# Recurrent-scan attention layers, then a gated feed-forward with codebook weights

A Trainium2 kernel in raw Bass, and a series of changes to it. Each change is traced through the code, then its result is given.

The kernel runs `ITEMS = L * NC` items, sixteen for four layers of four 512-token chunks, through a norm, a decaying scan, a mixing matmul and a small feed-forward that update `h`. It then projects and normalizes sixteen token tiles, and finally runs a gated feed-forward whose weights are chosen from a codebook, most of the gate and up weights by one-hot matmuls. The item loop is a software pipeline: in one step t the tensor, scalar and vector engines work between them on items t + 1, t, t - 1, t - 2 and t - 3. PSUM banks are shared between stages: `bank[0]` holds `mixed` and `back`, while `bank[1]` and `bank[2]` hold the variances and `spread`. Only counting semaphores order the engines, so each overwrite of a bank must wait, directly or through other counts, for the count that its last reader raises.

## The inputs

The reference program's inputs, by name, type and shape:

~~~text
L0_attn_x: float32 [1, 2048, 512]
L0_attn_Win: float32 [64, 512]
L0_attn_bin: float32 [64]
L0_attn_ln1_w: float32 [4, 64]
L0_attn_ln1_b: float32 [4, 64]
L0_attn_phz_re: float32 [4, 64]
L0_attn_phz_im: float32 [4, 64]
L0_attn_lc_re: float32 [4, 64]
L0_attn_lc_im: float32 [4, 64]
L0_attn_sc_lin: float32 [4, 64]
L0_attn_ln2_w: float32 [4, 64]
L0_attn_ln2_b: float32 [4, 64]
L0_attn_W1: float32 [4, 256, 64]
L0_attn_b1: float32 [4, 256]
L0_attn_W2: float32 [4, 64, 256]
L0_attn_b2: float32 [4, 64]
L0_attn_lnl_w: float32 [64]
L0_attn_lnl_b: float32 [64]
L0_attn_Wout: float32 [512, 64]
L0_attn_bout: float32 [512]
L0_ffn_codebook: float32 [8192, 8]
L0_ffn_idx_gate: int32 [1376, 64]
L0_ffn_idx_up: int32 [1376, 64]
L0_ffn_idx_down: int32 [512, 172]
~~~

## The kernel

This version passes the check below. Parts that the changes do not touch are left out, as marked.

~~~python
from contextlib import ExitStack
import numpy as np
import concourse.bass as bass
from concourse import mybir
F32 = mybir.dt.float32
F32R = mybir.dt.float32r
I32 = mybir.dt.int32
U16 = mybir.dt.uint16
ALU = mybir.AluOpType
ACT = mybir.ActivationFunctionType
P = 128
EPS = 1e-5
TINY = 1e-30
LN1_W, LN1_B, SC_LIN, LN2_W, LN2_B, B2, PHZ_RE, PHZ_IM, LC_RE, LC_IM, B1 = range(11)
PER_LAYER = 12
COS_C, SIN_C, DECAY, STATE0, B1P, B2C = 12, 13, 14, 15, 16, 18
LAYER_COLS = 19
def build(nc, a, out):
    L, D = a["L0_attn_ln1_w"].shape
    T, V = a["L0_attn_x"].shape[1:]
    FF = a["L0_attn_W1"].shape[1]
    CB, CS = a["L0_ffn_codebook"].shape
    INNER = a["L0_ffn_idx_gate"].shape[0]
    C = 512
    NC = T // C
    NT = T // P
    TPC = C // P
    KT = V // P
    FK = FF // P
    FULL = INNER // P
    REST = INNER - FULL * P
    TILES = FULL + 1
    JG = V // CS
    JD = P // CS
    JP = 2 * JG
    QUADS = JP // 4
    UNIT = QUADS // 2
    TURNS, PARTS = 4, 4
    BOTH = (0, 5)
    POOLED = sorted([2 * k + 1 for k in range(FULL)] + [2 * k for k in BOTH])
    UP_AFTER = (0, 0, 4, 7, 13, 17, 20, 24, 25, 26, 30, 33)
    def place_of(unit):
        return unit // 2 if unit % 2 else FULL + BOTH.index(unit // 2)
    def turns_of(unit):
        return range(1, TURNS) if unit in POOLED else range(TURNS)
    ORDER = [(unit, turn, part) for unit in range(2 * TILES) for turn in turns_of(unit) for part in range(PARTS)]
    ALL_QUADS = len(ORDER)
    LOW = 512
    LT = LOW // P
    HIGH = CB // LOW
    NL = L * PER_LAYER
    LNL_W, LNL_B, BIN, ROWS = NL, NL + 1, NL + 2, NL + 3
    ITEMS = L * NC
    WRING = 4
    BCS = 5
    RING = 3
    UPS = 2
    LEAD = 4
    IRING = RING + 1
    SUB = 32
    CHOSEN = 5
    EARLY = 8
    AHEAD_QUADS = sum(unit < 2 for unit, _, _ in ORDER) + LEAD
    ODD_SHARES = 5
    FIRST_SHARES = 9
    AHEAD_STEPS = range(9, 17)
    TURN_DOWN = (4, 3)
    TURN_LAST = 20
    REFILL = 12
    FIRST_DOWN = 13
    def shares_of(k):
        return FIRST_SHARES if k == 0 else ODD_SHARES if k % 2 and k < FULL - 1 else len(quads_of(k)) // NC
    def chunk_at(k, slot):
        c, share = divmod(slot, shares_of(k))
        return c + (1 if k == 0 else 0), share
    def last_of(k):
        return NC + 1 if k % 2 and k < FULL - 1 else NC
    def turn_slot(k):
        return TURN_LAST if k == FULL - 1 else TURN_DOWN[k % 2]
    def quads_in(t):
        slots = AHEAD_QUADS - EARLY
        return range(EARLY + -(-t * slots // ITEMS), EARLY + -(-(t + 1) * slots // ITEMS))
    def cand_of(quad):
        return quad % 3 if quad < AHEAD_QUADS else (quad - AHEAD_QUADS) % 3
    def cand_freed_by(quad):
        return max((q for q in range(quad) if cand_of(q) == cand_of(quad)), default=-1)
    def quads_of(k):
        first, last = (min(ALL_QUADS, sum(unit < 2 * n + 2 for unit, _, _ in ORDER) + LEAD) for n in (k, k + 1))
        return range(first, last)
    def unit_of(quad):
        return ORDER[quad][0]
    def round_of(quad):
        return quad // PARTS
    def rounds_through(unit):
        return sum(len(turns_of(u)) for u in range(unit + 1))
    def ends_round(quad):
        return quad % PARTS == PARTS - 1
    def ends_unit(quad):
        return 0 <= quad and ends_round(quad) and ORDER[quad][1] == TURNS - 1
    def rows_in(unit):
        return P if unit // 2 < FULL else REST
    def width(quad):
        return rows_in(unit_of(quad))
# ... lines 104 to 108 left out
    parts = nc.dram_tensor("index_parts", (FULL, QUADS, 2, 4, P), U16).ap()
    parts_rest = nc.dram_tensor("index_parts_rest", (QUADS, 2, 4, REST), U16).ap()
    with ctx:
        def sb(name, shape, dt=F32, where=ctx):
            return where.enter_context(nc.sbuf_tensor(name, shape, dt))
        def sem(name):
            return ctx.enter_context(nc.semaphore(name))
        bank = [ctx.enter_context(nc.psum_tensor(f"bank{i}", [P, 512], F32)) for i in range(5)]
        cand = [ctx.enter_context(nc.psum_tensor(f"cand{i}", [P, 512], F32)) for i in range(3)]
# ... lines 118 to 137 left out
        with setup_ctx, attn_ctx:
            def st(name, shape, dt=F32):
                return sb(name, shape, dt, setup_ctx)
            def at(name, shape, dt=F32):
                return sb(name, shape, dt, attn_ctx)
            xt = [st(f"xt{b}", [P, KT, C]) for b in range(2)]
# ... lines 144 to 158 left out
            win_in = st("win_in", [D, V])
            wout_in = st("wout_in", [P, KT, D])
            wint = st("wint", [P, KT, P])
            bout_row = st("bout_row", [1, V])
            w1t = at("w1t", [P, L, P])
            w2t = at("w2t", [P, L, FK, P])
            turn = at("turn", [P, L, P])
            mix = at("mix", [P, L, P])
            tab = at("tab", [P, L, C])
            work = at("work", [P, 13, C])
            h = at("h", [P, T])
            state = at("state", [P, 1])
            woutt = at("woutt", [D + 1, V])
            cols = at("cols", [P, L, LAYER_COLS])
            stats_in = at("stats_in", [P, NT, 6])
            last_cols = at("last_cols", [P, 4])
            mean_p = at("mean_p", [P, P])
            centre = at("centre", [P, P])
        sq1, rs1, xn, y, u, g, d = (work[:, n, :] for n in range(7))
        sq2 = [work[:, 7 + b, :] for b in range(2)]
        rs2, g2 = work[:, 9, :], work[:, 10, :]
        ff = work[:, 11:13, :]
        hn = [work[0:D + 1, 3 + b, :] for b in range(2)]
        tmp, tabq = work[:, 5:9, :], work[:, 9:13, :]
        stats_out = chosen[0][:, 0:6 * NT].rearrange("p (t s) -> p t s", s=6)
        high_i, low_i = (b[:, :, :].bitcast(I32) for b in (idx_high, idx_low))
        raw = work[:, 1:4, :].rearrange("p n c -> p (n c)")[:, 0:TILES * JP].rearrange("p (k j) -> p k j", k=TILES).bitcast(I32)
        x1t_hi, x1t_lo = [], []
        for c in range(NC):
# ... lines 188 to 195 left out
        def act_of(k):
            return (act_hi[:, k % 2, :], act_lo[:, k % 2, :]) if k < FULL else act_rest
        def wd_of(k):
            return wd[k % 2] if k < FULL else wd_rest
        sem_names = """consts_made masks_made iotas_made eps_made means_made centre_made
            first_index_in index_in index_down_in index_up_kept idx_cleared first_split idx_split rows_in x_in0 x_in1 x_in2 x_in3 w_in bout_in book_in
# ... lines 202 to 210 left out
        ROW_DMAS = 10 + FK + 3
# ... lines 212 to 227 left out
            def parts_out(k):
                sp.wait_ge(s["parts_kept"], k + 1)
                whole, nw = (parts[k], P) if k < FULL else (parts_rest, REST)
                for m in range(2):
                    sp.dma_start(whole[:, m, :, :], parts_t[k % 3][:, m, 0:nw]).then_inc(s[f"parts_out{k % 3}"], 16)
# ... lines 233 to 281 left out
        def _(pool):
# ... lines 283 to 304 left out
            def gather_up(n):
                pool.wait_ge(s["index_up_kept"], 2 if POOLED[n] >= 2 else 1)
                if n >= UPS:
                    pool.wait_ge(s["summed"], rounds_through(POOLED[n - UPS]))
# ... lines 309 to 330 left out
        def _(act):
            def load_x(c):
                act.dma_start(x[:, c * TPC:(c + 1) * TPC, :], x_in[:, c * TPC:(c + 1) * TPC, :]).then_inc(s[f"x_in{c}"], 16)
            load_x(0)
            act.dma_start(win_in[:, :], a["L0_attn_Win"]).then_inc(s["w_in"], 16)
# ... lines 336 to 339 left out
            for c in range(1, NC):
                load_x(c)
            def root(dst, src):
                return act.activation(dst, src, ACT.Abs_reciprocal_sqrt, bias=eps[0:dst.shape[0], :])
            def keep_parts(k, src):
# ... lines 345 to 356 left out
            def keep_w(n, dst, src):
                act.wait_ge(s["turned_w"], n)
                act.activation(dst, src, ACT.Copy).then_inc(s["w_kept"], 1)
            def keep_h(c, src):
                act.wait_ge(s["h_sum"], c + 1)
                act.activation(h[:, c * C:(c + 1) * C], src[:, :], ACT.Identity, bias=last_cols[:, 3:4]).then_inc(s["h_begun"], 1)
            def keep_picked(unit):
                nw = rows_in(unit)
                act.wait_ge(s["summed"], rounds_through(unit))
                if unit >= WRING:
                    act.wait_ge(s["up_made"], NC * ((unit - WRING) // 2 + 1))
                act.activation(w[unit % WRING][:, 0, :, 0:nw], bank[3 + unit % 2][:, 0:KT * nw].rearrange("p (q n) -> p q n", q=KT), ACT.Copy
                               ).then_inc(s["picked_hi"], 1)
            def square1(i):
                if i < NC:
                    act.wait_ge(s["h_begun"], i + 1)
                else:
                    act.wait_ge(s["h_made"], i - NC + 1)
                if i:
                    act.wait_ge(s["var1"], i)
                c = i % NC
                act.activation(sq1, h[:, c * C:(c + 1) * C], ACT.Square).then_inc(s["sq1_made"], 1)
            keep_parts(0, bank[0])
            keep_x(0, bank[1])
# ... lines 381 to 408 left out
            def normalize(t, shifted, signal):
                act.wait_ge(s["shift_made"], shifted)
                act.activation(x[:, t, :], x[:, t, :], ACT.Identity, bias=shift[:, t:t + 1], scale=rstd[:, t:t + 1]).then_inc(s[signal], 1)
            def keep_x1(t):
                act.wait_ge(s["x1_turned"], t + 1)
                act.activation(x1t_hi[t // TPC][:, :, (t % TPC) * P:(t % TPC + 1) * P],
                               turned_x1[t % 2][:, :].rearrange("p (k n) -> p k n", k=KT), ACT.Copy).then_inc(s["x1_hi"], 1)
            def square2(i):
                c = i % NC
                act.wait_ge(s["h_mid"], i + 1)
                if i >= 2:
                    act.wait_ge(s["var2"], i - 1)
                act.activation(sq2[i % 2], h[:, c * C:(c + 1) * C], ACT.Square).then_inc(s["sq2_made"], 1)
            def root1(i):
                act.wait_ge(s["var1"], i + 1)
                if i:
                    act.wait_ge(s["normed1"], min(i, ITEMS))
                if i > ITEMS:
                    act.wait_ge(s["hn_made"], i - ITEMS)
                root(rs1, bank[1][:, :]).then_inc(s["rs1_made"], 1)
            def root2(i):
                act.wait_ge(s["var2"], i + 1)
                if i:
                    act.wait_ge(s["normed2"], i)
                root(rs2, bank[2][:, :]).then_inc(s["rs2_made"], 1)
            def silus(i):
                lay = cols[:, i // NC, :]
                act.wait_ge(s["spread"], i + 1)
                if i:
                    act.wait_ge(s["ff_back"], i)
                for k in range(FK):
                    done = act.activation(ff[:, k, :], bank[1 + k][:, :], ACT.Silu, bias=lay[:, B1P + k:B1P + k + 1])
                done.then_inc(s["ff_made"], 1)
            kept = 0
            for t in range(ITEMS):
                root1(t)
                if t >= 2:
                    root2(t - 2)
                lay = cols[:, t // NC, :]
                act.wait_ge(s["normed1"], t + 1)
                if t:
                    act.wait_ge(s["scanned"], t)
                act.activation(y, xn, ACT.Silu, bias=lay[:, LN1_B:LN1_B + 1], scale=lay[:, LN1_W:LN1_W + 1]).then_inc(s["silu_made"], 1)
                if t:
                    square2(t - 1)
                if t >= 2:
                    silus(t - 2)
                square1(t + 1)
                act.preload_act_table(ACT.Abs_reciprocal_sqrt)
                while kept < unit_of(quads_in(t)[0]):
                    keep_picked(kept)
                    kept += 1
            root1(ITEMS)
            root2(ITEMS - 2)
            square2(ITEMS - 1)
            silus(ITEMS - 2)
            square1(ITEMS + 1)
            root1(ITEMS + 1)
            root2(ITEMS - 1)
            for n in range(NT + 2):
                if n == 2:
                    silus(ITEMS - 1)
                    square1(ITEMS + 2)
                if n == 4:
                    root1(ITEMS + 2)
                if n == 5:
                    square1(ITEMS + 3)
                if n == 7:
                    root1(ITEMS + 3)
                if n >= 2:
                    keep_x1(n - 2)
                if 1 <= n <= NT:
                    normalize(n - 1, n, "x1_made")
                if n < NT:
                    act.wait_ge(s["aggregated"], n + 1)
                    root(rstd[:, n:n + 1], mv[:, n, 1:2]).then_inc(s["rstd_made"], 1)
            def down_hi(k, n):
                act.wait_ge(s["turned_down"], k + 1)
                act.activation(wd_of(k)[0:n, 0, :], bank[2][0:n, :], ACT.Copy).then_inc(s["w_hi"], 1)
            def silu(k, n, c):
                done = NC * k + c
                act.wait_ge(s["gate_made"], done + 1)
                if done >= 2:
                    act.wait_ge(s["act_lo_made"], done - 1)
                act.activation(prod[0:n, c % 2, :], bank[0][0:n, :], ACT.Silu).then_inc(s["gate_silu"], 1)
            silu(0, P, 0)
            def product_hi(k, n, c):
                act.wait_ge(s["product"], NC * k + c + 1)
                act.activation(act_of(k)[0][0:n, c * C:(c + 1) * C], prod[0:n, c % 2, :], ACT.Copy).then_inc(s["act_hi_made"], 1)
            for k in range(FULL):
                shares = shares_of(k)
                quads = quads_of(k)
                for slot, quad in enumerate(quads):
                    c, share = chunk_at(k, slot)
                    if c < NC and share == shares // 2:
# ... lines 504 to 514 left out
            def out_roots(tiles, n, measured):
                act.wait_ge(s["aggregated"], NT + measured)
                tiles = slice(tiles, tiles + n)
                root(rstd[:, tiles], mv[:, tiles, 1:2].rearrange("p t o -> p (t o)")).then_inc(s["rstd_made"], 1)
            def out_chunk(c):
                out_roots(c * TPC, TPC, (c + 1) * TPC)
                for t in range(c * TPC, (c + 1) * TPC):
                    normalize(t, NT + c + 1, "out_normed")
            for c in range(NC):
                silu(FULL, REST, c)
                product_hi(FULL, REST, c)
                if c == 0:
                    down_hi(FULL, REST)
                if c >= 2:
                    out_chunk(c - 2)
            out_chunk(NC - 2)
            for n in range(TPC):
                t = (NC - 1) * TPC + n
                out_roots(t, 1, t + 1)
                normalize(t, NT + NC + n, "out_normed")
        @block.tensor
        def _(pe):
            def mm(dst, lhs, rhs, start=True, stop=True):
                return pe.matmul(dst, lhs, rhs, start=start, stop=stop)
            def exact3(dst, wt, v, start, stop):
                mm(dst, wt[0], v[0], start, False)
                mm(dst, wt[0], v[1], False, False)
                return mm(dst, wt[1], v[0], False, stop)
            def turn_parts(k, dst):
                for m, part in enumerate((idx_low, idx_high)):
                    done = pe.transpose(dst[0:JP, m * P:(m + 1) * P], part[:, k, :], ident[:, :])
                done.then_inc(s["parts_turned"], 1)
            def turn_x(t, dst):
                if t % TPC == 0:
                    pe.wait_ge(s[f"x_in{t // TPC}"], 16)
                for k in range(KT):
                    done = pe.transpose(dst[:, k * P:(k + 1) * P], x[:, t, k * P:(k + 1) * P], ident[:, :])
                done.then_inc(s["turned_x"], 1)
            def h_in(c, dst):
                pe.wait_ge(s["x_kept"], (c + 1) * TPC)
                for k in range(KT):
                    done = mm(dst[:, :], wint[:, k, :], xt[c % 2][:, k, :], k == 0, k == KT - 1)
                done.then_inc(s["h_sum"], 1)
            def candidates(quad):
                nw = 4 * width(quad)
                pe.wait_ge(s["one_hot_made"], quad + 1)
                if cand_freed_by(quad) >= 0:
                    pe.wait_ge(s["chosen_made"], cand_freed_by(quad) + 1)
                if quad == AHEAD_QUADS:
                    pe.wait_ge(s["x_added"], NT - 1)
                elif quad == AHEAD_QUADS + 1:
                    pe.wait_ge(s["x1_lo"], NT - 1)
                elif quad == AHEAD_QUADS + 2:
                    pe.wait_ge(s["x1_lo"], NT)
                for m in range(2):
                    for q in range(LT):
                        done = mm(cand[cand_of(quad)][:, 0:nw], book[m][:, q, :], one_hot[quad % 2][:, q, 0:nw],
                                  m == 0 and q == 0, m == 1 and q == LT - 1)
                done.then_inc(s["candidates"], 1)
            def add_up(quad):
                if not ends_round(quad):
                    return
                unit, turn, _ = ORDER[quad]
                first, nw = turn == turns_of(unit)[0], 4 * width(quad)
                sums = bank[3 + unit % 2]
                pe.wait_ge(s["chosen_made"], quad + 1)
                if unit >= 2 and first:
                    pe.wait_ge(s["picked_lo"], unit - 1)
                if unit in POOLED and turn == TURNS - 1:
                    turn_up(unit)
                for part in range(PARTS):
                    done = mm(sums[part * SUB:(part + 1) * SUB, 0:nw], adder[:, SUB - CS - CS * turn:2 * SUB - CS - CS * turn],
                              chosen[(quad + 1 - PARTS + part) % CHOSEN][:, 0:nw], first, turn == TURNS - 1)
                done.then_inc(s["summed"], 1)
# ... lines 589 to 636 left out
            for l in range(L):
                mm(bank[0][:, 8 + l:9 + l], centre[0:D, :], cols[0:D, l, B2:B2 + 1])
            mm(bank[0][:, 12:13], centre[0:D, :], last_cols[0:D, 2:3]).then_inc(s["sums_made"], 1)
            pe.wait_ge(s["w_kept"], 6)
            mm(bank[1][0:1, :], last_cols[0:D, 1:2], woutt[0:D, :]).then_inc(s["bout_sum"], 1)
            pe.wait_ge(s["b1_made"], 1)
            h_in(0, bank[2])
# ... lines 644 to 694 left out
            def turn_x1(tile):
                pe.wait_ge(s["x1_made"], tile + 1)
                if tile >= 2:
                    pe.wait_ge(s["x1_lo"], tile - 1)
                else:
                    pe.wait_ge(s["chosen_made"], AHEAD_QUADS)
                for k in range(KT):
                    done = pe.transpose(turned_x1[tile % 2][:, k * P:(k + 1) * P], x[:, tile, k * P:(k + 1) * P], ident[:, :])
                done.then_inc(s["x1_turned"], 1)
            def project(tile):
                c = tile // TPC
                pe.wait_ge(s["hn_made"], c + 1)
                if tile >= 2:
                    pe.wait_ge(s["x_added"], tile - 1)
                elif tile:
                    pe.wait_ge(s["picked_lo"], 2)
                else:
                    pe.wait_ge(s["chosen_made"], AHEAD_QUADS)
                mm(projected[tile % 2][:, :], hn[c % 2][:, (tile % TPC) * P:(tile % TPC + 1) * P], woutt[:, :]
                   ).then_inc(s["attn_out"], 1)
            def mixed(i):
                pe.wait_ge(s["damped"], i + 1)
                if i >= 3:
                    pe.wait_ge(s["h_made"], i - 2)
                mm(bank[0][:, :], mix[:, i // NC, :], d).then_inc(s["mixed"], 1)
            def variance1(i):
                pe.wait_ge(s["sq1_made"], i + 1)
                if i >= 3:
                    pe.wait_ge(s["ff_made"], min(ITEMS, i - 2))
                if i > ITEMS:
                    pe.wait_ge(s["rs1_made"], i)
                mm(bank[1][:, :], mean_p[0:D, :], sq1[0:D, :]).then_inc(s["var1"], 1)
            def variance2(i):
                t = i + 2
                pe.wait_ge(s["sq2_made"], i + 1)
                if t < ITEMS and t % NC:
                    pe.wait_ge(s["state_kept"], t // NC * (NC - 1) + t % NC)
                if i:
                    pe.wait_ge(s["ff_made"], i)
                mm(bank[2][:, :], mean_p[D:P, :], sq2[i % 2][D:P, :]).then_inc(s["var2"], 1)
            def back(i):
                pe.wait_ge(s["ff_made"], i + 1)
                pe.wait_ge(s["h_mid"], min(ITEMS, i + 3))
                if i:
                    pe.wait_ge(s["h_made"], i)
                for k in range(FK):
                    done = mm(bank[0][:, :], w2t[:, i // NC, k, :], ff[:, k, :], k == 0, k == FK - 1)
                done.then_inc(s["ff_back"], 1)
            def spread(i):
                pe.wait_ge(s["normed2"], i + 1)
                pe.wait_ge(s["rs1_made"], min(ITEMS + 2, i + 3))
                pe.wait_ge(s["rs2_made"], i + 1)
                for k in range(FK):
                    half = slice(k * D, (k + 1) * D)
                    done = mm(bank[1 + k][:, :], w1t[half, i // NC, :], g2[half, :])
                done.then_inc(s["spread"], 1)
            for t in range(ITEMS):
                quads = quads_in(t)
                if t % NC:
                    pe.wait_ge(s["scanned"], t)
                    if t >= 3:
                        pe.wait_ge(s["ff_made"], t - 2)
                    mm(bank[2][:, 0:1], turn[:, t // NC, :], g[:, C - 1:C]).then_inc(s["rotated"], 1)
                if t:
                    mixed(t - 1)
                variance1(t)
                if t >= 2:
                    variance2(t - 2)
                if t >= 3:
                    back(t - 3)
                candidates(quads[0])
                if t >= 2:
                    spread(t - 2)
                for quad in quads[1:]:
                    candidates(quad)
                for quad in quads:
                    add_up(quad - 1)
            def turn_down(k, n):
                if k % 2 or k == FULL:
                    pe.wait_ge(s["w_lo"], k)
                elif k:
                    pe.wait_ge(s["down_added"], NT * (k // 2))
                else:
                    pe.wait_ge(s["ff_made"], ITEMS)
                pe.wait_ge(s[f"down_in{k % RING}"], 16 * KT * (k // RING * JD + n // CS))
                for q in range(KT):
                    done = pe.transpose(bank[2][0:n, q * P:(q + 1) * P], stage_down[k % RING][:, q, 0:n], ident[:, :])
                done.then_inc(s["turned_down"], 1)
            def hidden(k, n, c, share, shares):
                done = NC * k + c
                count = 2 * KT * 3
                for m in range(share * count // shares, (share + 1) * count // shares):
                    is_up, (q, part) = m // (KT * 3), divmod(m % (KT * 3), 3)
                    first, last = m % (KT * 3) == 0, m % (KT * 3) == KT * 3 - 1
                    wt = w[(2 * k + is_up) % WRING]
                    dst, made, seen = (1, "up_made", "product") if is_up else (0, "gate_made", "gate_silu")
                    if c == 0 and first:
                        pe.wait_ge(s["picked_lo"], 2 * k + is_up + 1)
                    if m == 0 and k == 0:
                        pe.wait_ge(s["x1_lo"], (c + 1) * TPC)
                    if first and done:
                        pe.wait_ge(s[seen], done)
                    if first and not done:
                        pe.wait_ge(s["h_made"], ITEMS)
                        pe.wait_ge(s["rs1_made"], ITEMS + NC)
                    now = mm(bank[dst][0:n, :], wt[:, part // 2, q, 0:n], (x1t_hi, x1t_lo, x1t_hi)[part][c][:, q, :], first, last)
                    if last:
                        now.then_inc(s[made], 1)
            mixed(ITEMS - 1)
            variance1(ITEMS)
            variance2(ITEMS - 2)
            back(ITEMS - 3)
            project(0)
            spread(ITEMS - 2)
            project(1)
            variance1(ITEMS + 1)
            variance2(ITEMS - 1)
            back(ITEMS - 2)
            for n in range(1, NT + 1):
                if n == 3:
                    variance1(ITEMS + 2)
                    back(ITEMS - 1)
                if n == 6:
                    variance1(ITEMS + 3)
                if n + 1 < NT:
                    project(n + 1)
                if n == 1:
                    spread(ITEMS - 1)
                if n in AHEAD_STEPS:
                    hidden(0, P, 0, n - AHEAD_STEPS[0], len(AHEAD_STEPS))
                turn_x1(n - 1)
            def down(k, tiles, t, banks):
                i = (k - 1) // 2
                if t == 0:
                    pe.wait_ge(s["w_lo"], k + 1)
                if t % TPC == 0:
                    pe.wait_ge(s["act_hi_made"], NC * k + t // TPC + 1)
                    pe.wait_ge(s["act_lo_made"], NC * k + t // TPC + 1)
                if t >= len(banks):
                    pe.wait_ge(s["down_added"], NT * i + t + 1 - len(banks))
                tok = slice(t * P, (t + 1) * P)
                for m, tile in enumerate(tiles):
                    n = P if tile < FULL else REST
                    hi, lo = act_of(tile)
                    done = exact3(banks[t % len(banks)], (hi[0:n, tok], lo[0:n, tok]),
                                  (wd_of(tile)[0:n, 0, :], wd_of(tile)[0:n, 1, :]), m == 0, m == len(tiles) - 1)
                done.then_inc(s["down_made"], 1)
            for k in range(FULL):
                shares = shares_of(k)
                quads = quads_of(k)
                for slot in range(len(quads) + 1):
                    if slot < len(quads):
                        candidates(quads[slot])
                    if slot:
                        c, share = chunk_at(k, slot - 1)
                        if c < NC:
                            hidden(k, P, c, share, shares)
                    if slot == turn_slot(k):
                        turn_down(k, P)
                    if k % 2 and k < FULL - 1 and 0 <= slot - FIRST_DOWN < NT:
                        down(k, (k - 1, k), slot - FIRST_DOWN, (bank[2][:, :],))
                    if slot < len(quads):
                        if quads[slot] > AHEAD_QUADS:
                            add_up(quads[slot] - 2)
            add_up(ALL_QUADS - 1)
            for c in range(NC + 1):
                if c < NC:
                    hidden(FULL, REST, c, 0, 1)
                if c == 0:
                    turn_down(FULL, REST)
                else:
                    for t in range((c - 1) * TPC, c * TPC):
                        down(FULL, (FULL - 2, FULL - 1, FULL), t, (bank[2][:, :], cand[0][:, :], cand[1][:, :], cand[2][:, :]))
        @block.vector
        def _(v):
            chained = [0]
            def link(ins):
                chained[0] += 1
                ins.then_inc(s["link"], 1)
                v.wait_ge(s["link"], chained[0])
            def tt(o, x0, x1, op):
                return v.tensor_tensor(o, x0, x1, op)
            def by_quad(buf, k0, k1):
                return buf[:, k0:k1, :].rearrange("p k (g q j) -> p (k g) q j", q=UNIT, j=4)
            def strided(buf, k0, k1):
                return buf[:, k0:k1, :].rearrange("p k (g j q) -> p (k g) q j", q=UNIT, j=4)
# ... lines 881 to 886 left out
            def one_hots(quad):
                nw = 4 * width(quad)
                v.wait_ge(s[f"bc_in{quad % BCS}"], 16 * (quad // BCS + 1))
                if quad >= 2:
                    v.wait_ge(s["candidates"], quad - 1)
                for q in range(LT):
                    done = v.tensor_scalar(one_hot[quad % 2][:, q, 0:nw], bc[quad % BCS][:, 0:nw], low_of[:, q:q + 1], None,
                                           ALU.is_equal)
                done.then_inc(s["one_hot_made"], 1)
            def keep_rest(unit):
                nw = rows_in(unit)
                place = w[unit % WRING]
                v.wait_ge(s["picked_hi"], unit + 1)
                tt(place[:, 1, :, 0:nw], bank[3 + unit % 2][:, 0:KT * nw].rearrange("p (q n) -> p q n", q=KT),
                   place[:, 0, :, 0:nw].bitcast(F32), ALU.subtract).then_inc(s["picked_lo"], 1)
            def choose(quad):
                nw = 4 * width(quad)
                v.wait_ge(s["candidates"], quad + 1)
                if quad >= CHOSEN:
                    v.wait_ge(s["summed"], round_of(quad - CHOSEN) + 1)
                v.scalar_tensor_tensor(chosen[quad % CHOSEN][:, 0:nw], bc[quad % BCS][:, nw:2 * nw], high_of[:, 0:1], cand[cand_of(quad)][:, 0:nw],
                                       ALU.is_equal, ALU.mult).then_inc(s["chosen_made"], 1)
                if ends_unit(quad - 3):
                    keep_rest(unit_of(quad - 3))
# ... lines 911 to 936 left out
            S = [small[:, n, :] for n in range(12)]
# ... lines 938 to 1044 left out
            def measure(t, n):
                stats = (stats_in if n < NT else stats_out)[:, t, :]
                v.bn_stats(stats, x[:, t, :]).then_inc(s["stats_made"], 1)
            def aggregate(t, n):
                v.wait_ge(s["stats_made"], n + 1)
                v.bn_aggr(mv[:, t, :], (stats_in if n < NT else stats_out)[:, t, :]).then_inc(s["aggregated"], 1)
            def make_shift(first, n, roots):
                v.wait_ge(s["rstd_made"], roots)
                tiles = slice(first, first + n)
                v.scalar_tensor_tensor(shift[:, tiles], mv[:, tiles, 0:1].rearrange("p t o -> p (t o)"), -1.0, rstd[:, tiles],
                                       ALU.mult, ALU.mult).then_inc(s["shift_made"], 1)
            def keep_lo(t):
                v.wait_ge(s["x1_hi"], t + 1)
                tok = slice((t % TPC) * P, (t % TPC + 1) * P)
                tt(x1t_lo[t // TPC][:, :, tok], turned_x1[t % 2][:, :].rearrange("p (k n) -> p k n", k=KT),
                   x1t_hi[t // TPC][:, :, tok].bitcast(F32), ALU.subtract).then_inc(s["x1_lo"], 1)
            def add_mixed(i):
                c = i % NC
                hc = h[:, c * C:(c + 1) * C]
                v.wait_ge(s["mixed"], i + 1)
                tt(hc, hc, bank[0][:, :], ALU.add).then_inc(s["h_mid"], 1)
            def norm2(i):
                lay = cols[:, i // NC, :]
                v.wait_ge(s["rs2_made"], i + 1)
                v.wait_ge(s["h_mid"], i + 1)
                if i:
                    v.wait_ge(s["spread"], i)
                v.scalar_tensor_tensor(g2, h[:, i % NC * C:(i % NC + 1) * C], lay[:, LN2_W:LN2_W + 1], rs2,
                                       ALU.mult, ALU.mult).then_inc(s["normed2"], 1)
            def add_back(i):
                hc = h[:, i % NC * C:(i % NC + 1) * C]
                v.wait_ge(s["ff_back"], i + 1)
                v.wait_ge(s["h_mid"], i + 1)
                v.scalar_tensor_tensor(hc, bank[0][:, :], cols[:, i // NC, B2C:B2C + 1], hc, ALU.add, ALU.add).then_inc(s["h_made"], 1)
            def norm_last(c):
                v.wait_ge(s["rs1_made"], ITEMS + c + 1)
                v.wait_ge(s["h_made"], ITEMS - NC + c + 1)
                if c >= 2:
                    v.wait_ge(s["attn_out"], (c - 1) * TPC)
                v.scalar_tensor_tensor(hn[c % 2][0:D, :], h[0:D, c * C:(c + 1) * C], last_cols[0:D, 0:1], rs1[0:D, :], ALU.mult, ALU.mult
                                       ).then_inc(s["hn_made"], 1)
            for t in range(ITEMS):
                l, c = divmod(t, NC)
                quads = quads_in(t)
                if c:
                    v.wait_ge(s["rotated"], l * (NC - 1) + c)
                    v.tensor_copy(state[:, :], bank[2][:, 0:1]).then_inc(s["state_kept"], 1)
                if t:
                    add_mixed(t - 1)
                one_hots(quads[0] + 1)
                v.wait_ge(s["rs1_made"], t + 1)
                if t < NC:
                    v.wait_ge(s["h_begun"], t + 1)
                else:
                    v.wait_ge(s["h_made"], t - NC + 1)
                if t:
                    v.wait_ge(s["silu_made"], t)
                tt(xn, h[:, c * C:(c + 1) * C], rs1, ALU.mult).then_inc(s["normed1"], 1)
                if t >= 2:
                    norm2(t - 2)
                if t >= 3:
                    add_back(t - 3)
                v.wait_ge(s["silu_made"], t + 1)
                tt(u, y, tab[:, l, :], ALU.mult).then_inc(s["turned_back"], 1)
                v.wait_ge(s["turned_back"], t + 1)
                if c:
                    v.wait_ge(s["state_kept"], l * (NC - 1) + c)
                begin = state[:, :] if c else cols[:, l, STATE0:STATE0 + 1]
                v.tensor_tensor_scan(g, cols[:, l, DECAY:DECAY + 1].to_broadcast([P, C]), u, begin, ALU.mult, ALU.add
                                     ).then_inc(s["scanned"], 1)
                v.wait_ge(s["scanned"], t + 1)
                if t:
                    v.wait_ge(s["mixed"], t)
                tt(d, g, tab[:, l, :], ALU.mult).then_inc(s["damped"], 1)
                choose(quads[0])
                for quad in quads[1:]:
                    one_hots(quad + 1)
                    choose(quad)
            for b in range(2):
                v.memset(hn[b][D:D + 1, :], 1.0)
            add_mixed(ITEMS - 1)
            norm_last(0)
            norm2(ITEMS - 2)
            add_back(ITEMS - 3)
            for n in range(NT + 2):
                if n == 1:
                    norm2(ITEMS - 1)
                    add_back(ITEMS - 2)
                if n == 2:
                    norm_last(1)
                if n == 4:
                    add_back(ITEMS - 1)
                if n == 5:
                    norm_last(2)
                if n == 8:
                    norm_last(3)
                if n < NT:
                    v.wait_ge(s["attn_out"], n + 1)
                    tt(x[:, n, :], x[:, n, :], projected[n % 2][:, :], ALU.add).then_inc(s["x_added"], 1)
                if 1 <= n <= NT:
                    make_shift(n - 1, 1, n)
                if n < NT:
                    v.wait_ge(s["x_added"], n + 1)
# ... lines 1148 to 1152 left out
            def down_lo(k, n):
                v.wait_ge(s["w_hi"], k + 1)
                tt(wd_of(k)[0:n, 1, :], bank[2][0:n, :], wd_of(k)[0:n, 0, :].bitcast(F32), ALU.subtract).then_inc(s["w_lo"], 1)
            def product(k, n, c):
                v.wait_ge(s["up_made"], NC * k + c + 1)
                v.wait_ge(s["gate_silu"], NC * k + c + 1)
                pc = prod[0:n, c % 2, :]
                tt(pc, pc, bank[1][0:n, :], ALU.mult).then_inc(s["product"], 1)
            def product_lo(k, n, c):
                v.wait_ge(s["act_hi_made"], NC * k + c + 1)
                tok = slice(c * C, (c + 1) * C)
                tt(act_of(k)[1][0:n, tok], prod[0:n, c % 2, :], act_of(k)[0][0:n, tok].bitcast(F32), ALU.subtract
                   ).then_inc(s["act_lo_made"], 1)
            def add_down(i, t, banks):
                v.wait_ge(s["down_made"], NT * i + t + 1)
                tt(x[:, t, :], x[:, t, :], banks[t % len(banks)], ALU.add).then_inc(s["down_added"], 1)
            for k in range(FULL):
                shares = shares_of(k)
                quads = quads_of(k)
                for slot, quad in enumerate(quads):
# ... lines 1173 to 1182 left out
                    if quad > AHEAD_QUADS:
                        choose(quad - 1)
                    c, share = chunk_at(k, slot)
                    if 1 <= c < last_of(k) and share == 1:
                        product(k, P, c - 1)
                    if 1 <= c < last_of(k) and share == 2:
                        product_lo(k, P, c - 1)
                if k % 2 and k < FULL - 1:
                    for t in range(len(quads) - 1 - FIRST_DOWN, NT):
                        add_down(k // 2, t, (bank[2][:, :],))
            choose(ALL_QUADS - 1)
            product(FULL - 1, P, NC - 1)
            keep_rest(2 * TILES - 1)
            product_lo(FULL - 1, P, NC - 1)
            last_pair = FULL // 2 - 1
            for c in range(NC + 1):
                if c < NC:
                    product(FULL, REST, c)
                    product_lo(FULL, REST, c)
                if c == 0:
                    down_lo(FULL, REST)
                if c >= 2:
                    make_shift((c - 2) * TPC, TPC, NT + c - 1)
                if c:
                    for t in range((c - 1) * TPC, c * TPC):
                        add_down(last_pair, t, (bank[2][:, :], cand[0][:, :], cand[1][:, :], cand[2][:, :]))
                        v.wait_ge(s["down_added"], NT * last_pair + t + 1)
                        measure(t, NT + t)
                        aggregate(t, NT + t)
                        if t > NT - TPC:
                            make_shift(t - 1, 1, NT + NC - 1 + t - (NT - TPC))
            make_shift(NT - 1, 1, NT + NC - 1 + TPC)
_INS = ["L0_attn_x", "L0_attn_Win", "L0_attn_bin", "L0_attn_ln1_w", "L0_attn_ln1_b", "L0_attn_phz_re", "L0_attn_phz_im",
        "L0_attn_lc_re", "L0_attn_lc_im", "L0_attn_sc_lin", "L0_attn_ln2_w", "L0_attn_ln2_b", "L0_attn_W1", "L0_attn_b1",
        "L0_attn_W2", "L0_attn_b2", "L0_attn_lnl_w", "L0_attn_lnl_b", "L0_attn_Wout", "L0_attn_bout", "L0_ffn_codebook",
        "L0_ffn_idx_gate", "L0_ffn_idx_up", "L0_ffn_idx_down"]
def kernel(**inputs):
# ... lines 1220 to 1223 left out
    for name in _INS:
        array = np.ascontiguousarray(inputs[name])
        arrays[f"in_{name}"] = array
        args[name] = nc.dram_tensor(f"in_{name}", array.shape, mybir.dt.from_np(array.dtype), kind="ExternalInput").ap()
    shape = inputs["L0_attn_x"].shape
    out = nc.dram_tensor("out_x", shape, F32, kind="ExternalOutput").ap()
# ... lines 1230 to 1233 left out
~~~

## The check

Each version is built for the chip and then run in the instruction-level simulator with its race detector on. The run must end, and the outputs must be finite and agree with the reference within bounds. A version can fail by a data race (a PSUM bank conflict among them), a semaphore race, a deadlock, NaN or inf, wrong values, a read of memory that it has not written, or a refusal by the build. The simulator fills memory that was never written with NaN and refuses most reads of bytes that still belong to an earlier tile.

## Change 1, to the kernel above

~~~diff
--- before.py
+++ after.py
@@ -165,7 +165,7 @@
             turn = at("turn", [P, L, P])
             mix = at("mix", [P, L, P])
             tab = at("tab", [P, L, C])
-            work = at("work", [P, 13, C])
+            work = at("work", [P, 14, C])
             h = at("h", [P, T])
             state = at("state", [P, 1])
             woutt = at("woutt", [D + 1, V])
@@ -174,7 +174,8 @@
             last_cols = at("last_cols", [P, 4])
             mean_p = at("mean_p", [P, P])
             centre = at("centre", [P, P])
-        sq1, rs1, xn, y, u, g, d = (work[:, n, :] for n in range(7))
+        sq1, rs1, xn, y, u, g = (work[:, n, :] for n in range(6))
+        d = [work[:, n, :] for n in (6, 13)]
         sq2 = [work[:, 7 + b, :] for b in range(2)]
         rs2, g2 = work[:, 9, :], work[:, 10, :]
         ff = work[:, 11:13, :]
@@ -714,9 +715,11 @@
                    ).then_inc(s["attn_out"], 1)
             def mixed(i):
                 pe.wait_ge(s["damped"], i + 1)
-                if i >= 3:
-                    pe.wait_ge(s["h_made"], i - 2)
-                mm(bank[0][:, :], mix[:, i // NC, :], d).then_inc(s["mixed"], 1)
+                if i:
+                    pe.wait_ge(s["h_mid"], i)
+                if i >= 2:
+                    pe.wait_ge(s["h_made"], min(ITEMS - NC + 1, i - 1))
+                mm(bank[0][:, :], mix[:, i // NC, :], d[i % 2]).then_inc(s["mixed"], 1)
             def variance1(i):
                 pe.wait_ge(s["sq1_made"], i + 1)
                 if i >= 3:
@@ -734,7 +737,7 @@
                 mm(bank[2][:, :], mean_p[D:P, :], sq2[i % 2][D:P, :]).then_inc(s["var2"], 1)
             def back(i):
                 pe.wait_ge(s["ff_made"], i + 1)
-                pe.wait_ge(s["h_mid"], min(ITEMS, i + 3))
+                pe.wait_ge(s["h_mid"], i + 2 if i < ITEMS - 3 else ITEMS)
                 if i:
                     pe.wait_ge(s["h_made"], i)
                 for k in range(FK):
@@ -755,8 +758,6 @@
                     if t >= 3:
                         pe.wait_ge(s["ff_made"], t - 2)
                     mm(bank[2][:, 0:1], turn[:, t // NC, :], g[:, C - 1:C]).then_inc(s["rotated"], 1)
-                if t:
-                    mixed(t - 1)
                 variance1(t)
                 if t >= 2:
                     variance2(t - 2)
@@ -765,6 +766,8 @@
                 candidates(quads[0])
                 if t >= 2:
                     spread(t - 2)
+                if t:
+                    mixed(t - 1)
                 for quad in quads[1:]:
                     candidates(quad)
                 for quad in quads:
@@ -1089,8 +1092,6 @@
                 if c:
                     v.wait_ge(s["rotated"], l * (NC - 1) + c)
                     v.tensor_copy(state[:, :], bank[2][:, 0:1]).then_inc(s["state_kept"], 1)
-                if t:
-                    add_mixed(t - 1)
                 one_hots(quads[0] + 1)
                 v.wait_ge(s["rs1_made"], t + 1)
                 if t < NC:
@@ -1100,10 +1101,10 @@
                 if t:
                     v.wait_ge(s["silu_made"], t)
                 tt(xn, h[:, c * C:(c + 1) * C], rs1, ALU.mult).then_inc(s["normed1"], 1)
+                if t >= 3:
+                    add_back(t - 3)
                 if t >= 2:
                     norm2(t - 2)
-                if t >= 3:
-                    add_back(t - 3)
                 v.wait_ge(s["silu_made"], t + 1)
                 tt(u, y, tab[:, l, :], ALU.mult).then_inc(s["turned_back"], 1)
                 v.wait_ge(s["turned_back"], t + 1)
@@ -1113,10 +1114,12 @@
                 v.tensor_tensor_scan(g, cols[:, l, DECAY:DECAY + 1].to_broadcast([P, C]), u, begin, ALU.mult, ALU.add
                                      ).then_inc(s["scanned"], 1)
                 v.wait_ge(s["scanned"], t + 1)
+                if t >= 2:
+                    v.wait_ge(s["mixed"], t - 1)
+                tt(d[t % 2], g, tab[:, l, :], ALU.mult).then_inc(s["damped"], 1)
+                choose(quads[0])
                 if t:
-                    v.wait_ge(s["mixed"], t)
-                tt(d, g, tab[:, l, :], ALU.mult).then_inc(s["damped"], 1)
-                choose(quads[0])
+                    add_mixed(t - 1)
                 for quad in quads[1:]:
                     one_hots(quad + 1)
                     choose(quad)
~~~

The change gives `d` a second buffer, moves `mixed(t - 1)` behind `spread(t - 2)` and `add_mixed(t - 1)` behind `choose(quads[0])`, puts `add_back` before `norm2`, and rewrites the waits in `mixed` and `back`. Two things are to be checked: whether every read of `bank[0]` by `add_mixed` and `add_back` finishes before `mixed` or `back` overwrites it, and whether the new order of the three engines contains no circular wait.

In tensor step t, `back(t - 3)` is issued and then `mixed(t - 1)`. `mixed(i)` waits for `h_mid` at i, the count after `add_mixed(i - 1)`, and from i = 2 for `h_made` at `min(ITEMS - NC + 1, i - 1)`. Inside the loop that is i - 1, the count after `add_back(i - 2)`, and `back(i - 2)` is the latest back. For `mixed(ITEMS - 1)` it is 13, which covers `back(12)`, the last one in the loop. `back(i)` follows `mixed(i + 1)` and waits for `h_mid` at i + 2; `back(ITEMS - 3)` follows `mixed(ITEMS - 1)` and waits for all 16. Every read of `bank[0]` precedes the next write.

In step t, `back(t - 3)` needs only counts from step t - 1. It releases `add_back(t - 3)`; `norm2(t - 2)` needs `root2(t - 2)`, at the head of the scalar step. Then come `spread(t - 2)`, `mixed(t - 1)`, `add_mixed(t - 1)`, and last `square2(t - 1)` and `silus(t - 2)`. `d[t % 2]` waits for `mixed(t - 2)`, its previous reader, issued one tensor step earlier. No wait points forward.

Verdict: it passes the check.

Result: the version passed the check.

## Change 2, on top of change 1

~~~diff
--- before.py
+++ after.py
@@ -450,10 +450,10 @@
                 if t:
                     act.wait_ge(s["scanned"], t)
                 act.activation(y, xn, ACT.Silu, bias=lay[:, LN1_B:LN1_B + 1], scale=lay[:, LN1_W:LN1_W + 1]).then_inc(s["silu_made"], 1)
+                if t >= 2:
+                    silus(t - 2)
                 if t:
                     square2(t - 1)
-                if t >= 2:
-                    silus(t - 2)
                 square1(t + 1)
                 act.preload_act_table(ACT.Abs_reciprocal_sqrt)
                 while kept < unit_of(quads_in(t)[0]):
@@ -715,8 +715,6 @@
                    ).then_inc(s["attn_out"], 1)
             def mixed(i):
                 pe.wait_ge(s["damped"], i + 1)
-                if i:
-                    pe.wait_ge(s["h_mid"], i)
                 if i >= 2:
                     pe.wait_ge(s["h_made"], min(ITEMS - NC + 1, i - 1))
                 mm(bank[0][:, :], mix[:, i // NC, :], d[i % 2]).then_inc(s["mixed"], 1)
~~~

The change puts `silus(t - 2)` before `square2(t - 1)` and removes the wait on `h_mid` from `mixed`. Two things are to be checked: whether `silus(t - 2)` can finish without anything that depends on the later `square2(t - 1)`, and whether the remaining waits order each `add_mixed` read of `bank[0]` before the next `mixed` writes it, from the first items to `mixed(ITEMS - 1)`.

`silus(t - 2)` waits for `spread` at t - 1 and `ff_back` at t - 2. `spread(t - 2)` needs `norm2(t - 2)`, `root1(t)` and `root2(t - 2)`; both roots head the same scalar step, and `norm2(t - 2)` needs `h_mid` t - 1 from vector step t - 1. `back(t - 3)` needs counts of earlier steps. Nothing there depends on `square2(t - 1)`.

For i from 2 to 14, `back(i - 2)` precedes `mixed(i)` in its tensor step and itself waits for `h_mid` at i. For i = 1, `variance2(0)` waits for `square2(0)`, which waits for `h_mid` 1. These order `add_mixed(i - 1)` before `mixed(i)`.

`mixed(ITEMS - 1)` follows `mixed(14)` with no back between. Step 15 holds only quad 27, and `add_up(26)` returns at once. The remaining waits are `damped` 16 and `h_made` 13. In vector step 15 the write of `d` and `add_back(12)` both stand before `add_mixed(14)`. Both counts can be reached while `add_mixed(14)` has still to read `bank[0]`, so the tensor engine can overwrite it under the reader.

Verdict: it fails with a data race.

Result: the version failed with a data race.

~~~text
PsumBankConflict: PSUM bank conflict (core 0): PE WRITE(bank0) and the earlier DVE READ(bank0) both use PSUM bank 0, partitions 0-31, and nothing orders them: the earlier instruction is DVE instruction #488 and engine PE is only synchronized with DVE instructions through #486. Two engines may not access one 2048-byte PSUM bank within the same 32-partition quadrant at the same time, reads included and whether or not their bytes overlap (here partitions 0-127 on DVE and 0-127 on PE): the bank is one single-ported RAM per partition and the hardware does not arbitrate. On trn2 the NEFF runs to completion and NRT reports TRAINIUM_NC_ERROR_TYPE_PSUM_COLLISION (NRT_EXEC_COMPLETED_WITH_ERR, code 1004), a colliding read can return corrupted data and a colliding Activation or DVE write is mostly dropped; measured for every pairing of a PE write, an Activation read or write and a DVE read or write in one block, clean across quadrants and across banks. Order the two with a semaphore wait, or put them on different banks. (neuron-cc's scheduler fences such pairs, in a pass concourse does not run; Tile serializes the accesses to each PSUM bank.)
[cut]
~~~

## Change 3, on top of change 1

~~~diff
--- before.py
+++ after.py
@@ -450,39 +450,43 @@
                 if t:
                     act.wait_ge(s["scanned"], t)
                 act.activation(y, xn, ACT.Silu, bias=lay[:, LN1_B:LN1_B + 1], scale=lay[:, LN1_W:LN1_W + 1]).then_inc(s["silu_made"], 1)
+                if t >= 2:
+                    silus(t - 2)
                 if t:
                     square2(t - 1)
-                if t >= 2:
-                    silus(t - 2)
                 square1(t + 1)
                 act.preload_act_table(ACT.Abs_reciprocal_sqrt)
                 while kept < unit_of(quads_in(t)[0]):
                     keep_picked(kept)
                     kept += 1
+            def tile_root(n):
+                act.wait_ge(s["aggregated"], n + 1)
+                root(rstd[:, n:n + 1], mv[:, n, 1:2]).then_inc(s["rstd_made"], 1)
             root1(ITEMS)
             root2(ITEMS - 2)
             square2(ITEMS - 1)
+            root2(ITEMS - 1)
+            tile_root(0)
             silus(ITEMS - 2)
+            silus(ITEMS - 1)
             square1(ITEMS + 1)
-            root1(ITEMS + 1)
-            root2(ITEMS - 1)
-            for n in range(NT + 2):
+            for n in range(1, NT + 2):
                 if n == 2:
-                    silus(ITEMS - 1)
                     square1(ITEMS + 2)
+                if n == 3:
+                    root1(ITEMS + 2)
                 if n == 4:
-                    root1(ITEMS + 2)
-                if n == 5:
                     square1(ITEMS + 3)
-                if n == 7:
+                if n == 6:
                     root1(ITEMS + 3)
                 if n >= 2:
                     keep_x1(n - 2)
                 if 1 <= n <= NT:
                     normalize(n - 1, n, "x1_made")
+                if n == 1:
+                    root1(ITEMS + 1)
                 if n < NT:
-                    act.wait_ge(s["aggregated"], n + 1)
-                    root(rstd[:, n:n + 1], mv[:, n, 1:2]).then_inc(s["rstd_made"], 1)
+                    tile_root(n)
             def down_hi(k, n):
                 act.wait_ge(s["turned_down"], k + 1)
                 act.activation(wd_of(k)[0:n, 0, :], bank[2][0:n, :], ACT.Copy).then_inc(s["w_hi"], 1)
@@ -723,7 +727,7 @@
             def variance1(i):
                 pe.wait_ge(s["sq1_made"], i + 1)
                 if i >= 3:
-                    pe.wait_ge(s["ff_made"], min(ITEMS, i - 2))
+                    pe.wait_ge(s["ff_made"], i - 2 if i <= ITEMS else ITEMS)
                 if i > ITEMS:
                     pe.wait_ge(s["rs1_made"], i)
                 mm(bank[1][:, :], mean_p[0:D, :], sq1[0:D, :]).then_inc(s["var1"], 1)
@@ -732,7 +736,9 @@
                 pe.wait_ge(s["sq2_made"], i + 1)
                 if t < ITEMS and t % NC:
                     pe.wait_ge(s["state_kept"], t // NC * (NC - 1) + t % NC)
-                if i:
+                if i == ITEMS - 1:
+                    pe.wait_ge(s["rs2_made"], i)
+                elif i:
                     pe.wait_ge(s["ff_made"], i)
                 mm(bank[2][:, :], mean_p[D:P, :], sq2[i % 2][D:P, :]).then_inc(s["var2"], 1)
             def back(i):
@@ -745,8 +751,8 @@
                 done.then_inc(s["ff_back"], 1)
             def spread(i):
                 pe.wait_ge(s["normed2"], i + 1)
-                pe.wait_ge(s["rs1_made"], min(ITEMS + 2, i + 3))
-                pe.wait_ge(s["rs2_made"], i + 1)
+                pe.wait_ge(s["rs1_made"], min(ITEMS + 1, i + 3))
+                pe.wait_ge(s["rs2_made"], i + 1 if i < ITEMS - 2 else ITEMS)
                 for k in range(FK):
                     half = slice(k * D, (k + 1) * D)
                     done = mm(bank[1 + k][:, :], w1t[half, i // NC, :], g2[half, :])
@@ -807,22 +813,22 @@
             variance1(ITEMS)
             variance2(ITEMS - 2)
             back(ITEMS - 3)
+            variance2(ITEMS - 1)
             project(0)
             spread(ITEMS - 2)
             project(1)
+            spread(ITEMS - 1)
+            back(ITEMS - 2)
             variance1(ITEMS + 1)
-            variance2(ITEMS - 1)
-            back(ITEMS - 2)
             for n in range(1, NT + 1):
+                if n == 2:
+                    back(ITEMS - 1)
                 if n == 3:
                     variance1(ITEMS + 2)
-                    back(ITEMS - 1)
-                if n == 6:
+                if n == 5:
                     variance1(ITEMS + 3)
                 if n + 1 < NT:
                     project(n + 1)
-                if n == 1:
-                    spread(ITEMS - 1)
                 if n in AHEAD_STEPS:
                     hidden(0, P, 0, n - AHEAD_STEPS[0], len(AHEAD_STEPS))
                 turn_x1(n - 1)
@@ -1126,16 +1132,16 @@
             for b in range(2):
                 v.memset(hn[b][D:D + 1, :], 1.0)
             add_mixed(ITEMS - 1)
+            norm2(ITEMS - 2)
             norm_last(0)
-            norm2(ITEMS - 2)
             add_back(ITEMS - 3)
             for n in range(NT + 2):
                 if n == 1:
                     norm2(ITEMS - 1)
+                if n == 2:
                     add_back(ITEMS - 2)
-                if n == 2:
                     norm_last(1)
-                if n == 4:
+                if n == 3:
                     add_back(ITEMS - 1)
                 if n == 5:
                     norm_last(2)
~~~

The change puts `silus` before `square2` in the loop and reorders the last items, with `variance2(ITEMS - 1)`, `tile_root(0)` and `spread(ITEMS - 1)` issued earlier and several wait counts rewritten. Two things are to be checked: whether `tile_root(0)` can complete before `silus(ITEMS - 2)` is issued, and whether `silus(ITEMS - 2)` has read `bank[1]` and `bank[2]` before `spread(ITEMS - 1)` writes them.

`tile_root(0)` waits for `aggregated` 1. Vector trip n = 1 calls `make_shift(0, 1, 1)`, which awaits that root, so tile 0 is aggregated in trip 0. Trip 0 needs `project(0)`, hence `norm_last(0)` with `root1(ITEMS)`, and `add_back(ITEMS - 3)`, hence `back(ITEMS - 3)` with `ff_made` 14 from `silus(13)` in the loop. `variance2(ITEMS - 1)`, ahead of `project(0)`, needs `square2(15)` and `root2(14)`, both ahead of `tile_root(0)`. None of these needs `silus(14)`, so the root completes.

`spread(14)` fills `bank[1]` and `bank[2]` for `silus(14)`, and `spread(15)` is the next writer of both. It waits for `normed2` 16, `rs1_made` 17 and `rs2_made` 16. On the scalar queue `root2(15)` raises `rs2_made` to 16 before `tile_root(0)` and `silus(14)`. `norm2(15)` waits for `rs2_made` 16, `h_mid` 16 and `spread` 15.

None of these counts is `ff_made` 15, the only one that `silus(14)` raises. In the version it starts from, `variance2(15)` awaited it ahead of `spread(15)`; here `rs2_made` 15 replaces it. The first matmul of `spread(15)` therefore overwrites `bank[1]` while `silus(14)` may be reading it.

Verdict: it fails with a data race.

Result: the version failed with a data race.

~~~text
PsumBankConflict: PSUM bank conflict (core 0): PE WRITE(bank1) and the earlier Activation READ(bank1) both use PSUM bank 1, partitions 0-31, and nothing orders them: the earlier instruction is Activation instruction #162 and engine PE is only synchronized with Activation instructions through #160. Two engines may not access one 2048-byte PSUM bank within the same 32-partition quadrant at the same time, reads included and whether or not their bytes overlap (here partitions 0-127 on Activation and 0-127 on PE): the bank is one single-ported RAM per partition and the hardware does not arbitrate. On trn2 the NEFF runs to completion and NRT reports TRAINIUM_NC_ERROR_TYPE_PSUM_COLLISION (NRT_EXEC_COMPLETED_WITH_ERR, code 1004), a colliding read can return corrupted data and a colliding Activation or DVE write is mostly dropped; measured for every pairing of a PE write, an Activation read or write and a DVE read or write in one block, clean across quadrants and across banks. Order the two with a semaphore wait, or put them on different banks. (neuron-cc's scheduler fences such pairs, in a pass concourse does not run; Tile serializes the accesses to each PSUM bank.)
[cut]
~~~

## Change 4, on top of change 1

~~~diff
--- before.py
+++ after.py
@@ -450,39 +450,43 @@
                 if t:
                     act.wait_ge(s["scanned"], t)
                 act.activation(y, xn, ACT.Silu, bias=lay[:, LN1_B:LN1_B + 1], scale=lay[:, LN1_W:LN1_W + 1]).then_inc(s["silu_made"], 1)
+                if t >= 2:
+                    silus(t - 2)
                 if t:
                     square2(t - 1)
-                if t >= 2:
-                    silus(t - 2)
                 square1(t + 1)
                 act.preload_act_table(ACT.Abs_reciprocal_sqrt)
                 while kept < unit_of(quads_in(t)[0]):
                     keep_picked(kept)
                     kept += 1
+            def tile_root(n):
+                act.wait_ge(s["aggregated"], n + 1)
+                root(rstd[:, n:n + 1], mv[:, n, 1:2]).then_inc(s["rstd_made"], 1)
             root1(ITEMS)
             root2(ITEMS - 2)
             square2(ITEMS - 1)
+            root2(ITEMS - 1)
+            tile_root(0)
             silus(ITEMS - 2)
+            silus(ITEMS - 1)
             square1(ITEMS + 1)
-            root1(ITEMS + 1)
-            root2(ITEMS - 1)
-            for n in range(NT + 2):
+            for n in range(1, NT + 2):
                 if n == 2:
-                    silus(ITEMS - 1)
                     square1(ITEMS + 2)
+                if n == 3:
+                    root1(ITEMS + 2)
                 if n == 4:
-                    root1(ITEMS + 2)
-                if n == 5:
                     square1(ITEMS + 3)
-                if n == 7:
+                if n == 6:
                     root1(ITEMS + 3)
                 if n >= 2:
                     keep_x1(n - 2)
                 if 1 <= n <= NT:
                     normalize(n - 1, n, "x1_made")
+                if n == 1:
+                    root1(ITEMS + 1)
                 if n < NT:
-                    act.wait_ge(s["aggregated"], n + 1)
-                    root(rstd[:, n:n + 1], mv[:, n, 1:2]).then_inc(s["rstd_made"], 1)
+                    tile_root(n)
             def down_hi(k, n):
                 act.wait_ge(s["turned_down"], k + 1)
                 act.activation(wd_of(k)[0:n, 0, :], bank[2][0:n, :], ACT.Copy).then_inc(s["w_hi"], 1)
@@ -723,7 +727,7 @@
             def variance1(i):
                 pe.wait_ge(s["sq1_made"], i + 1)
                 if i >= 3:
-                    pe.wait_ge(s["ff_made"], min(ITEMS, i - 2))
+                    pe.wait_ge(s["ff_made"], i - 2 if i <= ITEMS else ITEMS)
                 if i > ITEMS:
                     pe.wait_ge(s["rs1_made"], i)
                 mm(bank[1][:, :], mean_p[0:D, :], sq1[0:D, :]).then_inc(s["var1"], 1)
@@ -732,7 +736,9 @@
                 pe.wait_ge(s["sq2_made"], i + 1)
                 if t < ITEMS and t % NC:
                     pe.wait_ge(s["state_kept"], t // NC * (NC - 1) + t % NC)
-                if i:
+                if i == ITEMS - 1:
+                    pe.wait_ge(s["rs2_made"], i)
+                elif i:
                     pe.wait_ge(s["ff_made"], i)
                 mm(bank[2][:, :], mean_p[D:P, :], sq2[i % 2][D:P, :]).then_inc(s["var2"], 1)
             def back(i):
@@ -745,8 +751,10 @@
                 done.then_inc(s["ff_back"], 1)
             def spread(i):
                 pe.wait_ge(s["normed2"], i + 1)
-                pe.wait_ge(s["rs1_made"], min(ITEMS + 2, i + 3))
-                pe.wait_ge(s["rs2_made"], i + 1)
+                if i == ITEMS - 1:
+                    pe.wait_ge(s["ff_made"], i)
+                pe.wait_ge(s["rs1_made"], min(ITEMS + 1, i + 3))
+                pe.wait_ge(s["rs2_made"], i + 1 if i < ITEMS - 2 else ITEMS)
                 for k in range(FK):
                     half = slice(k * D, (k + 1) * D)
                     done = mm(bank[1 + k][:, :], w1t[half, i // NC, :], g2[half, :])
@@ -807,22 +815,22 @@
             variance1(ITEMS)
             variance2(ITEMS - 2)
             back(ITEMS - 3)
+            variance2(ITEMS - 1)
             project(0)
             spread(ITEMS - 2)
             project(1)
+            spread(ITEMS - 1)
+            back(ITEMS - 2)
             variance1(ITEMS + 1)
-            variance2(ITEMS - 1)
-            back(ITEMS - 2)
             for n in range(1, NT + 1):
+                if n == 2:
+                    back(ITEMS - 1)
                 if n == 3:
                     variance1(ITEMS + 2)
-                    back(ITEMS - 1)
-                if n == 6:
+                if n == 5:
                     variance1(ITEMS + 3)
                 if n + 1 < NT:
                     project(n + 1)
-                if n == 1:
-                    spread(ITEMS - 1)
                 if n in AHEAD_STEPS:
                     hidden(0, P, 0, n - AHEAD_STEPS[0], len(AHEAD_STEPS))
                 turn_x1(n - 1)
@@ -1126,16 +1134,16 @@
             for b in range(2):
                 v.memset(hn[b][D:D + 1, :], 1.0)
             add_mixed(ITEMS - 1)
+            norm2(ITEMS - 2)
             norm_last(0)
-            norm2(ITEMS - 2)
             add_back(ITEMS - 3)
             for n in range(NT + 2):
                 if n == 1:
                     norm2(ITEMS - 1)
+                if n == 2:
                     add_back(ITEMS - 2)
-                if n == 2:
                     norm_last(1)
-                if n == 4:
+                if n == 3:
                     add_back(ITEMS - 1)
                 if n == 5:
                     norm_last(2)
~~~

The change puts `silus` before `square2` in the loop, issues the last `variance2`, `spread` and root steps earlier, and makes `spread(ITEMS - 1)` wait on `ff_made`. Two things are to be checked: whether `bank[1]` and `bank[2]` are fully read before each reordered `variance1`, `variance2` or `spread` overwrites them, and whether the tail's waits on `ff_made`, `aggregated` and `rs2_made` can all be met in the new order.

With ITEMS = 16, `variance1(16)` and `variance2(14)` wait for `ff_made` 14, so `silus(13)` has read both banks. `variance2(15)` waits for `rs2_made` 15, from `root2(14)`, the reader of `bank[2]`. `spread(14)` waits for `rs1_made` 17 and `rs2_made` 16, from `root1(16)` and `root2(15)`. `spread(15)` waits for `ff_made` 15, so `silus(14)` has read both banks. `variance1(17)` waits for `ff_made` 16, and the two later variances also wait for `rs1_made` 18 and 19.

In the loop `silus(t - 2)` needs `spread(t - 2)` and `back(t - 3)`, and neither needs `square2(t - 1)`. On the scalar queue of the tail `root2(15)` needs `norm2(14)` and `variance2(15)`; neither needs a later scalar instruction. `tile_root(0)` needs vector trip 0; its `project(0)` needs `norm_last(0)`, which uses `root1(16)`, and `back(13)`, which `add_back(13)` ahead of the trip awaits, uses `silus(13)` from the loop. `silus(14)` needs `spread(14)` and `back(13)`. It releases `spread(15)` and `back(14)`, which release `silus(15)`. `norm2(15)` in trip 1 needs `root2(15)` and `spread(14)`, and `make_shift(0, 1, 1)` needs `tile_root(0)`, already passed. `back(15)` at n = 2 uses `silus(15)` and `add_back(14)` of vector trip 2. Every awaited count comes from earlier work.

Verdict: it passes the check.

Result: the version passed the check.

## Change 5, on top of change 4

~~~diff
--- before.py
+++ after.py
@@ -528,10 +528,11 @@
             for c in range(NC):
                 silu(FULL, REST, c)
                 product_hi(FULL, REST, c)
-                if c == 0:
+                if c == 1:
                     down_hi(FULL, REST)
-                if c >= 2:
-                    out_chunk(c - 2)
+                if c >= 3:
+                    out_chunk(c - 3)
+            out_chunk(NC - 3)
             out_chunk(NC - 2)
             for n in range(TPC):
                 t = (NC - 1) * TPC + n
@@ -868,13 +869,13 @@
                         if quads[slot] > AHEAD_QUADS:
                             add_up(quads[slot] - 2)
             add_up(ALL_QUADS - 1)
-            for c in range(NC + 1):
+            for c in range(NC + 2):
                 if c < NC:
                     hidden(FULL, REST, c, 0, 1)
-                if c == 0:
+                if c == 1:
                     turn_down(FULL, REST)
-                else:
-                    for t in range((c - 1) * TPC, c * TPC):
+                if c >= 2:
+                    for t in range((c - 2) * TPC, (c - 1) * TPC):
                         down(FULL, (FULL - 2, FULL - 1, FULL), t, (bank[2][:, :], cand[0][:, :], cand[1][:, :], cand[2][:, :]))
         @block.vector
         def _(v):
@@ -1206,16 +1207,16 @@
             keep_rest(2 * TILES - 1)
             product_lo(FULL - 1, P, NC - 1)
             last_pair = FULL // 2 - 1
-            for c in range(NC + 1):
+            for c in range(NC + 2):
                 if c < NC:
                     product(FULL, REST, c)
                     product_lo(FULL, REST, c)
-                if c == 0:
+                if c == 1:
                     down_lo(FULL, REST)
+                if c >= 3:
+                    make_shift((c - 3) * TPC, TPC, NT + c - 2)
                 if c >= 2:
-                    make_shift((c - 2) * TPC, TPC, NT + c - 1)
-                if c:
-                    for t in range((c - 1) * TPC, c * TPC):
+                    for t in range((c - 2) * TPC, (c - 1) * TPC):
                         add_down(last_pair, t, (bank[2][:, :], cand[0][:, :], cand[1][:, :], cand[2][:, :]))
                         v.wait_ge(s["down_added"], NT * last_pair + t + 1)
                         measure(t, NT + t)
~~~

The change delays the final tile's `turn_down`, `down_hi` and `down_lo` to the second chunk, and its `down`, `add_down`, `make_shift` and `out_chunk` work by one chunk. Two things are to be checked: whether the `rstd_made`, `aggregated` and `shift_made` counts still name the same tiles on both engines, and whether the tensor, scalar and vector engines reach every awaited count without a circular wait.

The first phase makes sixteen tile roots and sixteen shifts. `out_chunk(j)` for j = 0, 1, 2 then waits for `aggregated` at 16 + 4(j + 1), raises `rstd_made` to 17 + j and normalizes after `shift_made` 17 + j. Vector trip c = j + 3 calls `make_shift` for tiles 4j to 4j + 3 with `NT + c - 2`, which is 17 + j. The last four tiles take roots 20 to 23, and their shifts await and produce the same counts. Both engines name the same tiles.

In trip 1 `turn_down` follows `hidden`, `down_hi` follows `product_hi` and `down_lo` follows `product_lo`, and none of their producers waits for work that stands behind its waiter. Tensor trip 2 starts `down` with `w_lo` from trip 1; tiles 0 to 3 need no `down_added`. Vector trip 2 adds and aggregates them. In trip 3 `product` and `product_lo` of chunk 3 precede `make_shift`, so the scalar engine reaches `out_chunk(0)` with `aggregated` 20 already supplied. Each later `down` of tile t awaits the add of tile t - 4, one vector trip back. Every awaited count is reached.

Verdict: it passes the check.

Result: the version passed the check.
